# A change to a kernel

A Trainium2 kernel in Tile for eight cores. Each change is traced through the code before it is run; then its result is given, and at the end why.

## The inputs

From the reference program:

~~~python
kernel_name = 'mk_adaln_d1_jaxref_r8_fc2da2'
_drawn_inputs = setup_float32
def setup_float32(seed: int=0):
    np.random.seed(seed)
    _w = jnp.asarray
    def _L0_attn_setup():
        import math
        import jax, jax.numpy as jnp
        import numpy as np
        N_HEADS = 16
        LOCAL_HEADS = 8
        GLOBAL_HEADS = N_HEADS - LOCAL_HEADS
        WINDOW = 32
        NEG_INF = -1e+30
        key = jax.random.key(0)
        ks = jax.random.split(key, 6)
        B, S, E = (1, 512, 128)
        inp = {'hidden_states': jax.random.normal(ks[0], (B, S, E), dtype=jnp.float32), 'Wq': jax.random.normal(ks[1], (E, E), dtype=jnp.float32) * (1.0 / math.sqrt(E)), 'Wk': jax.random.normal(ks[2], (E, E), dtype=jnp.float32) * (1.0 / math.sqrt(E)), 'Wv': jax.random.normal(ks[3], (E, E), dtype=jnp.float32) * (1.0 / math.sqrt(E)), 'Wo': jax.random.normal(ks[4], (E, E), dtype=jnp.float32) * (1.0 / math.sqrt(E)), 'bo': jnp.zeros((E,), dtype=jnp.float32)}
        return inp
    _L0_attn_in = _L0_attn_setup()
    def _L0_ffn_setup():
        import jax, jax.numpy as jnp
        import numpy as np
        E = 16
        H = 128
        F = 256
        TOP_K = 1
        B, S = (2, 128)
        key = jax.random.key(0)
        ks = jax.random.split(key, 7)
        s = 0.02
        return {'hidden_states': jax.random.normal(ks[0], (B, S, H), jnp.float32), 'w_router': jax.random.normal(ks[1], (E, H), jnp.float32) * s, 'gate_up_proj': jax.random.normal(ks[2], (E, H, 2 * F), jnp.float32) * s, 'down_proj': jax.random.normal(ks[3], (E, F, H), jnp.float32) * s, 'w_gate': jax.random.normal(ks[4], (F, H), jnp.float32) * s, 'w_up': jax.random.normal(ks[5], (F, H), jnp.float32) * s, 'w_down': jax.random.normal(ks[6], (H, F), jnp.float32) * s}
    _L0_ffn_in = _L0_ffn_setup()
    _L0_c = _w((lambda *s: np.random.randn(*s).astype(np.float32) * 0.05)(4, 128))
    _L0_wmod = _w((lambda *s: np.random.randn(*s).astype(np.float32) * 0.05)(128, 6 * 128) * 128 ** (-0.5))
    _d = {'L0_attn_hidden_states': _L0_attn_in['hidden_states'], 'L0_attn_Wq': _L0_attn_in['Wq'], 'L0_attn_Wk': _L0_attn_in['Wk'], 'L0_attn_Wv': _L0_attn_in['Wv'], 'L0_attn_Wo': _L0_attn_in['Wo'], 'L0_attn_bo': _L0_attn_in['bo'], 'L0_ffn_w_router': _L0_ffn_in['w_router'], 'L0_ffn_gate_up_proj': _L0_ffn_in['gate_up_proj'], 'L0_ffn_down_proj': _L0_ffn_in['down_proj'], 'L0_ffn_w_gate': _L0_ffn_in['w_gate'], 'L0_ffn_w_up': _L0_ffn_in['w_up'], 'L0_ffn_w_down': _L0_ffn_in['w_down'], 'L0_c': _L0_c, 'L0_wmod': _L0_wmod}
    _x0 = _d['L0_attn_hidden_states']
    _d['L0_attn_hidden_states'] = jax.random.normal(jax.random.fold_in(jax.random.key(0), 1), (4, 1024, 128), dtype=_x0.dtype)
    del _x0
    return _d
def setup_float32(seed=0):
    import zlib
    import numpy as np
    out = dict(_drawn_inputs(seed))
    spreads = {'L0_attn_bo': (0.0, 0.324)}
    factors = {'L0_ffn_w_router': 8.0,
     'L0_ffn_gate_up_proj': 8.0,
     'L0_ffn_down_proj': 8.0,
     'L0_ffn_w_gate': 8.0,
     'L0_ffn_w_up': 8.0,
     'L0_ffn_w_down': 8.0}
    for name, (base, spread) in spreads.items():
        noise = np.random.default_rng([zlib.crc32(name.encode()), seed]).standard_normal(out[name].shape)
        drawn = base * np.exp(spread * noise) if base else spread * noise
        out[name] = jnp.asarray(drawn.astype(out[name].dtype))
    for name, factor in factors.items():
        out[name] = (out[name] * factor).astype(out[name].dtype)
    return out
def setup_inputs():
    return {k: jnp.asarray(v).astype(jnp.bfloat16) for k, v in setup_float32(0).items()}
~~~

## The kernel

This version passes the check below.

~~~python
import numpy as np
import ml_dtypes
import concourse.bass as bass
import concourse.tile as tile
from concourse import mybir
ACT = mybir.ActivationFunctionType
OP = mybir.AluOpType
AX = mybir.AxisListType
ET = mybir.EngineType
F32 = mybir.dt.float32
F16 = mybir.dt.float16
BF = mybir.dt.bfloat16
NEXP = 16
CAP = 48
RSQ8 = 1.0 / np.sqrt(8.0)
def input_shard_spec():
    ab = ("core_a", "core_b")
    return {
        "L0_attn_hidden_states": (ab, None, None),
        "L0_c": (ab, None),
    }
def _band_masks():
    m = np.zeros((2, 128, 496), np.float32)
    kk = (2 * (np.arange(128) % 64) + np.arange(128) // 64)[:, None]
    n = np.arange(80)[None]
    for c in range(2):
        t = 4 * (n // 2) + 2 * c + n % 2
        diag = (kk <= t)[:, :64]
        band = (kk <= t) & (kk >= t - 32)
        m[c, :, 0:192] = np.tile(diag, (1, 3))
        m[c, :, 192:272] = band
        m[c, :, 272:400] = np.tile(band[:, :64], (1, 2))
        m[c, :, 400:432] = np.tile(band[:, 64:80], (1, 2))
    return m.astype(ml_dtypes.bfloat16)
def _consts():
    p = np.arange(128)
    bf = np.zeros((128, 416), np.float32)
    bf[:, 0:128] = np.eye(128)
    bf[:, 128:256] = p[:, None] < p[None, :]
    bf[:, 256:384] = 1.0
    bf[:, 384:400] = 64.0 * (15 - np.arange(16))[None]
    bf[:, 400:416] = (p[:, None] // 8) == np.arange(16)[None]
    col = np.zeros((128, 18), np.float32)
    for j in range(4):
        col[:, j] = ((p % 32) // 8 == j) * RSQ8
    col[:, 4:12] = p[:, None] + 128.0 * np.arange(8)[None]
    col[:, 13] = 1.0
    col[:, 16] = 1.0
    hf = np.zeros((128, 128 + NEXP * CAP), np.float16)
    hf[:, 0:128] = np.eye(128)
    hf[:, 128:] = (64 * np.arange(NEXP)[:, None] + np.arange(CAP)[None]).reshape(1, -1)
    return bf.astype(ml_dtypes.bfloat16), col, hf
def kernel(tc, ins, outs):
    nc = tc.nc
    x = ins["L0_attn_hidden_states"]
    out = outs[0]
    V, S, G, T = nc.vector, nc.scalar, nc.gpsimd, nc.tensor
    cbf_np, col_np, chf_np = _consts()
    masks_d = nc.inline_tensor(_band_masks(), name="bandmasks")
    cbf_d = nc.inline_tensor(cbf_np, name="cbf")
    chf_d = nc.inline_tensor(chf_np, name="chf")
    colc_d = nc.inline_tensor(col_np, name="colc")
    with (
        tc.sbuf_pool(name="w", bufs=1) as W,
        tc.sbuf_pool(name="pt", bufs=8) as PTP,
        tc.sbuf_pool(name="pp", bufs=3) as PP,
        tc.psum_pool(name="ps2", bufs=2) as PS2,
        tc.psum_pool(name="pso", bufs=2) as PSO,
        tc.psum_pool(name="ps1", bufs=2) as PS1,
        tc.manual_schedule(engines={ET.PE, ET.Activation, ET.DVE, ET.Pool, ET.SP}),
    ):
        def sb(shape, dt, name):
            return W.tile(shape, dt, name=name)
        def two(shape, dt, name):
            return PS2.tile(shape, dt, name=name, tag="two")
        def one(shape, dt, name):
            return PS1.tile(shape, dt, name=name, tag="one")
        def obank(shape, dt, name):
            return PSO.tile(shape, dt, name=name, tag="o")
        xa = [sb([128, 4, 128], BF, f"xa{g}") for g in range(2)]
        wqkvo = sb([128, 4, 128], BF, "wqkvo")
        cT = sb([128, 1], BF, "cT")
        wmod = sb([128, 6, 128], BF, "wmod")
        chf = sb([128, 128 + NEXP * CAP], F16, "chf")
        cbf = sb([128, 416], BF, "cbf")
        colc_t = sb([128, 18], F32, "colc")
        mask = sb([128, 496], BF, "mask")
        xq = sb([128, 2, 2, 128], BF, "xq")
        boT = sb([128, 1], BF, "boT")
        wr = sb([16, 128], BF, "wr")
        wgu = sb([128, 4, 128], BF, "wgu")
        wd = sb([128, 256], BF, "wd")
        egu = sb([128, NEXP, 512], BF, "egu")
        edn = sb([128, NEXP, 2, 128], BF, "edn")
        wz = sb([128, 512], BF, "wz")
        V.memset(wz[:], 0.0)
        S.dma_start(out=cT[:], in_=ins["L0_c"].rearrange("o e -> e o"))
        for g in range(2):
            nc.sync.dma_start(
                out=xa[g][:].rearrange("p (b w) e -> p b (w e)", b=2),
                in_=x[0, 512 * g : 512 * g + 512, :].rearrange("(b p w) e -> p b (w e)", b=2, w=2),
            )
            if g == 0:
                S.dma_start(out=wmod[:], in_=ins["L0_wmod"].rearrange("k (j e) -> k j e", j=6))
                G.dma_start(out=chf[:, 0:128], in_=chf_d[:, 0:128])
                G.dma_start(out=cbf[:], in_=cbf_d[:, :])
        for n, k in ((1, "Wk"), (0, "Wq"), (2, "Wv")):
            nc.sync.dma_start(out=wqkvo[:, n, :], in_=ins["L0_attn_" + k][:, :])
        S.preload_act_table(ACT.Exp)
        G.dma_start(out=colc_t[:], in_=colc_d[:, :])
        par = nc.sync.snap(nc.sync.partition_id() % 2)
        nc.sync.dma_start(out=mask[:], in_=masks_d[bass.ds(par, 1), :, :])
        nc.sync.dma_start(
            out=xq[:].rearrange("p s w e -> p s (w e)"),
            in_=x[0].rearrange("(s i c w) e -> i s c (w e)", i=128, c=2, w=2)[:, :, bass.ds(par, 1), :],
        )
        G.dma_start(out=wqkvo[:, 3, :], in_=ins["L0_attn_Wo"][:, :])
        G.dma_start(out=boT[:], in_=ins["L0_attn_bo"].rearrange("(e o) -> e o", o=1))
        G.dma_start(out=wr[:], in_=ins["L0_ffn_w_router"][:, :])
        ident = cbf[:, 0:128]
        tri = cbf[:, 128:256]
        ones = cbf[:, 256:384]
        e64 = cbf[0:1, 384:400]
        idh = chf[:, 0:128]
        iota = chf[:, 128:]
        addv = colc_t[:, 12:18]
        va = [sb([128, 4, 16, 32], BF, f"va{g}") for g in range(2)]
        mhalf = sb([128, 4], F32, "mhalf")
        onesh = sb([1, 256], F16, "onesh")
        onesq = sb([128, 128], F16, "onesq")
        onesm = sb([128, 128], F32, "onesm")
        G.memset(mhalf[:], -0.5)
        V.memset(va[0][:], 0.0)
        V.memset(va[0][:, :, :, 8:9], 1.0)
        par_v = V.snap(V.partition_id() % 2)
        y = [sb([128, 8, 128], BF, f"y{h}") for h in range(2)]
        nt = [sb([128, 8, 4, 8], F16, f"nt{h}") for h in range(2)]
        th = sb([128, 1], F32, "th")
        sc16 = sb([128, 1], F16, "sc16")
        md = sb([128, 6], F32, "md")
        sg = sb([128, 2], F32, "sg")
        mg = sb([128, 2], F32, "mg")
        mdv = md[:].rearrange("p (a b) -> p a b", a=2)
        sa, ca1, ga = md[:, 0:1], md[:, 1:2], md[:, 2:3]
        sbm, cb1, gb = md[:, 3:4], md[:, 4:5], md[:, 5:6]
        xh = [sb([128, 4, 128], F16, f"xh{g}") for g in range(2)]
        st = sb([128, 8, 6], F32, "st")
        mv = sb([128, 8, 2], F32, "mv")
        rs = [sb([128, 4], F32, f"rs{g}") for g in range(2)]
        hT = [sb([128, 512], F16, f"hT{g}") for g in range(2)]
        wT = sb([128, 3, 128], F16, "wT")
        kT = [sb([128, 512], F16, f"kT{g}") for g in range(2)]
        qo = [sb([128, 256], F16, f"qo{g}") for g in range(2)]
        qm = [sb([128, 4, 256], F16, f"qm{g}") for g in range(2)]
        S.activation(th[:], cT[:], ACT.Tanh, scale=0.5)
        def spin(dst, n):
            for _ in range(n):
                T.matmul(dst, wz[:, 0:128], wz[:], start=True, stop=True, skip_group_check=True)
        warm = obank([128, 512], F32, "warm")
        spin(warm[:], 9)
        def stats(g):
            for j in range(4):
                V.bn_stats(st[:, 4 * g + j, :], xa[g][:, j, :])
            for j in range(4):
                V.bn_aggr(mv[:, 4 * g + j, :], st[:, 4 * g + j, :])
            V.tensor_scalar(rs[g][:], mv[:, 4 * g : 4 * g + 4, 1], 1e-5, None, OP.add)
            G.tensor_tensor(rs[g][:], rs[g][:], mhalf[:], OP.pow)
        def xhat(eng, g, j):
            eng.tensor_scalar(xh[g][:, j, :], xa[g][:, j, :], mv[:, 4 * g + j, 0:1], rs[g][:, j : j + 1], OP.subtract, OP.mult)
        stats(0)
        stats(1)
        V.scalar_tensor_tensor(sc16[:], th[:], 1.0, cT[:], OP.add, OP.mult)
        pw = one([128, 3, 128], BF, "pw")
        pm = one([128, 6], F32, "pm")
        for n in (1, 0):
            T.transpose(pw[:, n, :], wqkvo[:, n, :], ident)
        for j in range(6):
            T.matmul(pm[:, j : j + 1], wmod[:, j, :], sc16[:], start=True, stop=True)
        T.transpose(pw[:, 2, :], wqkvo[:, 2, :], ident)
        spin(warm[:], 3)
        V.scalar_tensor_tensor(md[:], pm[:], 0.5, addv, OP.mult, OP.add)
        nmr = sb([128, 1], F32, "nmr")
        V.scalar_tensor_tensor(nmr[:], mv[:, 3, 0:1], -1.0, rs[0][:, 3:4], OP.mult, OP.mult)
        for j in range(3):
            xhat(V, 0, j)
        for n in (1, 0):
            S.copy(
                wT[:, n, :].rearrange("p (r t x) -> p t r x", r=4, t=2),
                pw[:, n, :].rearrange("p (t r x) -> p t r x", t=2, r=4),
            )
        S.copy(wT[:, 2, :], pw[:, 2, :])
        S.activation(xh[0][:, 3, :], xa[0][:, 3, :], ACT.Identity, scale=rs[0][:, 3:4], bias=nmr[:])
        def own(pq):
            return pq.rearrange("p (b h w i c) -> p b h i w c", b=2, h=2, w=2, c=2)
        def qown(g, pq):
            for b in range(2):
                V.tensor_copy(
                    qo[g][:, 128 * b : 128 * b + 128].rearrange("p (h i w) -> p h i w", h=2, w=2),
                    own(pq)[:, b, :, :, :, bass.ds(par_v, 1)].rearrange("p h i w c -> p h i (w c)"),
                )
        def qmask(eng, g, j):
            eng.tensor_scalar(qm[g][:, j, :], qo[g][:], colc_t[:, j : j + 1], None, OP.mult)
        def vaug(g, pv):
            V.tensor_copy(va[g][:, :, :, 0:8], pv[:].rearrange("p j (h d) -> p j h d", d=8))
        def key(t, j):
            return t[:, 128 * (j % 4) : 128 * (j % 4) + 128]
        def tok(t):
            return t.rearrange("p (h w i) -> p w h i", h=2, w=2)
        def px_(t):
            return t.rearrange("p w (h i) -> p w h i", h=2)
        def vmm(g, pv):
            for j in range(4):
                T.matmul(pv[:, j, :], key(hT[g][:], j), wT[:, 2, :], start=True, stop=True)
        pxs = [one([128, 2, 128], F16, "px") for b in range(2)]
        for b in range(2):
            for w in range(2):
                T.transpose(pxs[b][:, w, :], xh[0][:, 2 * b + w, :], idh)
        for b in range(2):
            V.tensor_scalar(tok(hT[0][:, 256 * b : 256 * b + 256]), px_(pxs[b][:]), ca1, sa, OP.mult, OP.add)
        spin(warm[:], 1)
        pk0, pq0 = one([128, 512], F32, "pk0"), one([128, 512], F32, "pq0")
        for p, n in ((pq0, 0), (pk0, 1)):
            for b in range(2):
                T.matmul(p[:, 256 * b : 256 * b + 256], wT[:, n, :], hT[0][:, 256 * b : 256 * b + 256], start=True, stop=True)
        xhat(V, 1, 0)
        xhat(V, 1, 1)
        qown(0, pq0[:])
        S.copy(kT[0][:], pk0[:])
        for j in (2, 3):
            qmask(V, 0, j)
        xhat(V, 1, 2)
        xhat(V, 1, 3)
        pv0 = obank([128, 4, 128], F32, "pv0")
        vmm(0, pv0)
        spin(warm[:], 2)
        nc.sync.dma_start(out=wgu[:, 0:2, :], in_=ins["L0_ffn_w_gate"].rearrange("(a p) h -> p a h", p=128))
        nc.sync.dma_start(out=wgu[:, 2:4, :], in_=ins["L0_ffn_w_up"].rearrange("(a p) h -> p a h", p=128))
        nc.sync.dma_start(out=wd[:], in_=ins["L0_ffn_w_down"][:, :])
        nc.sync.dma_start(out=chf[:, 128:], in_=chf_d[:, 128:])
        for q in range(4):
            nc.sync.dma_start(
                out=egu[:, 4 * q : 4 * q + 4, :],
                in_=ins["L0_ffn_gate_up_proj"][4 * q : 4 * q + 4].rearrange("e h f -> h e f"),
            )
            if q % 2:
                r = q // 2
                nc.sync.dma_start(
                    out=edn[:, 8 * r : 8 * r + 8],
                    in_=ins["L0_ffn_down_proj"][8 * r : 8 * r + 8].rearrange("e (a p) h -> p e a h", p=128),
                )
        G.memset(onesh[:], 1.0)
        G.memset(onesq[:], 1.0)
        G.memset(onesm[:], 1.0 / 128.0)
        G.memset(va[1][:], 0.0)
        G.memset(va[1][:, :, :, 8:9], 1.0)
        for h in range(2):
            G.memset(y[h][:], 0.0)
        def chunks(h):
            j0 = 4 * h
            dg3 = []
            c = 192
            for k, j in enumerate((j0, j0 + 1, j0 + 3)):
                q0 = 64 * (j - j0)
                dg3.append((j, q0, 64, 64 * k))
                if q0 + 64 < 256:
                    dg3.append((j, q0 + 64, 192 - q0, c))
                    c += 192 - q0
            dg1 = [(u, j0 + 2, 128, 64, 64 * u) for u in range(2)] + [(u, j0 + 2, 192, 64, 128 + 64 * u) for u in range(2)]
            glob = {u: ("g3", 512, [(u,) + t for t in dg3]) for u in range(2)}
            loc0 = [(u, j0 + k, 64 * k, 80, 240 * u + 80 * k) for u in range(2) for k in range(3)]
            loc1 = [(u, j0 + 3, 192, 64, 64 * u) for u in range(2)]
            if h:
                loc1 += [(u, 3, 0, 16, 128 + 16 * u) for u in range(2)]
            l0, l1 = ("l0", 480, loc0), ("l1", 160 if h else 128, loc1)
            gm = ("g1", 256, dg1)
            if h == 0:
                return [l0, l1, glob[0], gm, glob[1]]
            full = {(u, k): ("gf", 512, [(u, 2 * k, 0, 256, 0), (u, 2 * k + 1, 0, 256, 256)]) for u in range(2) for k in range(2)}
            return [full[0, 0], full[0, 1], l0, l1, glob[0], gm, glob[1], full[1, 0], full[1, 1]]
        def scores(h, ch, rp, nspin=0):
            kind, width, items = ch
            ps = two([128, 2, 512], F32, "ps")
            loc = kind[0] == "l"
            spin(ps[:, 0, :], nspin)
            for u, j, q0, n, c0 in items:
                for rr in range(2):
                    r = 2 * rp + rr
                    rows = slice(32 * r, 32 * r + 32)
                    T.matmul(
                        ps[:, rr, c0 : c0 + n],
                        key(kT[j // 4][rows, :], j),
                        qm[h][rows, (2 if loc else 0) + u, q0 : q0 + n],
                        start=True,
                        stop=True,
                        tile_position=(32 * r, 0),
                        skip_group_check=True,
                    )
            return ps
        def expmask(h, ch, ps):
            kind, width, items = ch
            pt = PTP.tile([128, 2, 512], BF, name="pt", tag="pt")
            S.activation(pt[:, :, :width], ps[:, :, :width], ACT.Exp)
            return pt
        def domask(h, ch, pt):
            kind, width, items = ch
            eng = G if h and kind[0] == "g" else V
            if kind == "g3":
                eng.tensor_mul(pt[:, :, 0:192], pt[:, :, 0:192], mask[:, 0:192].unsqueeze(1).to_broadcast([128, 2, 192]))
            elif kind == "g1":
                eng.tensor_mul(pt[:, :, 0:128], pt[:, :, 0:128], mask[:, 0:128].unsqueeze(1).to_broadcast([128, 2, 128]))
            elif kind == "l0":
                for rr in range(2):
                    pv_ = pt[:, rr, :480].rearrange("p (m n) -> p m n", m=6)
                    eng.tensor_mul(pv_, pv_, mask[:, 192:272].unsqueeze(1).to_broadcast([128, 6, 80]))
            elif kind == "l1":
                mk = mask[:, 272 : 272 + width]
                eng.tensor_mul(pt[:, :, :width], pt[:, :, :width], mk.unsqueeze(1).to_broadcast([128, 2, width]))
        O = {}
        started = set()
        def pvmm(h, ch, pts):
            kind, width, items = ch
            t = 1 if kind[0] == "l" else 0
            if (h, t) not in O:
                O[h, t] = obank([128, 2, 256], F32, "po")
            po = O[h, t]
            for u, j, q0, n, c0 in items:
                for r in range(4):
                    T.matmul(
                        po[32 * r : 32 * r + 32, u, q0 : q0 + n],
                        va[j // 4][:, j % 4, 8 * t + 2 * r + u, :],
                        pts[r // 2][:, r % 2, c0 : c0 + n],
                        start=(h, t, r) not in started,
                        stop=False,
                        tile_position=(0, 32 * r),
                        skip_group_check=True,
                    )
                    started.add((h, t, r))
        def norm(h, t, us=(0, 1)):
            for k in ([us] if len(us) == 2 else [us]):
                u0, nu = k[0], len(k)
                xt = PP.tile([128, 2, 8, 32], F32, name="xt", tag="xt")
                V.transpose(xt[:, u0 : u0 + nu].rearrange("p u b x -> p (u b x)"), O[h, t][:, u0 : u0 + nu, :].rearrange("p u n -> p (u n)"))
                rl = PP.tile([128, 2, 8], F32, name="rl", tag="rl")
                V.reciprocal(rl[:, u0 : u0 + nu], xt[:, u0 : u0 + nu, :, 8])
                dst = nt[h][:, :, 2 * t + u0 : 2 * t + u0 + nu, :].rearrange("p b u d -> p u b d")
                V.tensor_mul(dst, xt[:, u0 : u0 + nu, :, 0:8], rl[:, u0 : u0 + nu].unsqueeze(3).to_broadcast([128, nu, 8, 8]))
        woh = sb([128, 128], F16, "woh")
        woT = sb([128, 128], F16, "woT")
        bogf = sb([128, 1], F32, "bogf")
        brow = sb([1, 128], F16, "brow")
        wrT = sb([128, 16], F32, "wrT")
        wrp = sb([128, 16], F32, "wrp")
        wrc = sb([128, 16], F32, "wrc")
        cB = sb([128, 16], F32, "cB")
        wds = sb([128, 256], BF, "wds")
        wgT = sb([128, 6, 128], BF, "wgT")
        dg = sb([128, 3, 128], F16, "dg")
        cbB = sb([128, 2, 128], F32, "cbB")
        gbB = sb([128, 128], BF, "gbB")
        eds = sb([128, NEXP, 2, 128], BF, "eds")
        bog = sb([128, 1], F16, "bog")
        def gates():
            V.tensor_scalar(sg[:], mdv[:, :, 2], 0.0, 2.0, OP.is_ge, OP.mult)
            V.tensor_scalar(sg[:], sg[:], -1.0, None, OP.add)
            V.tensor_mul(mg[:], sg[:], mdv[:, :, 2])
            V.tensor_scalar(mg[:], mg[:], 0.25, None, OP.max)
            V.tensor_mul(mdv[:, :, 2], sg[:], mg[:])
        def prep_a():
            G.tensor_scalar(
                woh[:].rearrange("p (r t x) -> p t r x", r=4, t=2),
                wqkvo[:, 3, :].rearrange("p (t r x) -> p t r x", t=2, r=4),
                ga,
                None,
                OP.mult,
            )
            G.tensor_tensor(bog[:], boT[:], ga, OP.mult)
            G.tensor_scalar(wds[:], wd[:], gb, 0.5, OP.mult, OP.mult)
            for k, v in enumerate((cb1, sbm, gb)):
                G.tensor_scalar(dg[:, k, :], idh, v, 0.5 if k == 2 else 1.0, OP.mult, OP.mult)
        def prep_b():
            pz = one([128, 512], F32, "pz")
            pzh = pz[:].bitcast(F16)
            pzb = pz[:].bitcast(BF)
            T.transpose(pzh[:, 0:128], woh[:], idh)
            T.transpose(pzb[:, 256:272], wr[:], ident[0:16, 0:16])
            T.matmul(pz[0:1, 256:384], bog[:], idh, start=True, stop=True)
            V.tensor_copy(woT[:], pzh[:, 0:128])
            V.tensor_copy(wrT[:], pzb[:, 256:272])
            V.tensor_copy(brow[:], pz[0:1, 256:384])
            V.tensor_scalar(wrp[:], wrT[:], cb1, None, OP.mult)
        def prep_c():
            pz = one([128, 2, 16], F32, "pz")
            T.matmul(pz[:, 0, :], onesm[:], wrp[:], start=True, stop=True)
            T.matmul(pz[:, 1, :], sbm.to_broadcast([128, 128]), wrT[:], start=True, stop=True)
            V.tensor_sub(wrc[:], wrp[:], pz[:, 0, :])
            V.tensor_copy(cB[:], pz[:, 1, :])
        def prep_d():
            pz = one([128, 6, 128], BF, "pz")
            for n in range(4):
                T.transpose(pz[:, n, :], wgu[:, n, :], ident)
            for n in range(2):
                T.transpose(pz[:, 4 + n, :], wds[:, 128 * n : 128 * n + 128], ident)
            V.tensor_copy(wgT[:], pz[:])
        def prep_e():
            pz = one([128, 3, 128], F32, "pz")
            T.matmul(pz[:], onesq[:], dg[:], start=True, stop=True)
            V.tensor_copy(cbB[:], pz[:, 0:2, :])
            V.tensor_copy(gbB[:], pz[:, 2, :])
        def edscale(k):
            G.tensor_tensor(
                eds[:, 2 * k : 2 * k + 2].rearrange("p e a h -> p (e a) h"),
                edn[:, 2 * k : 2 * k + 2].rearrange("p e a h -> p (e a) h"),
                gbB[:].unsqueeze(1).to_broadcast([128, 4, 128]),
                OP.mult,
            )
        mine = [sb([128, 2, 128], BF, f"mine{h}") for h in range(2)]
        def post(h):
            tail = h == 1
            attnT = sb([128, 256], F16, f"attnT{h}")
            V.transpose(attnT[:], nt[h][:].rearrange("p b s d -> p (b s d)"))
            aw = attnT[:].rearrange("p (i w) -> p w i", w=2)
            yield
            def residual(px1, first):
                for w in range(2):
                    T.matmul(px1[:, w, :], ident, xq[:, h, w, :], start=(first and w == 0), stop=False, skip_group_check=True)
                for w in range(2):
                    T.matmul(px1[:, w, :], onesh[:, 0:128], brow[:], start=False, stop=False, skip_group_check=True)
                for w in range(2):
                    T.matmul(px1[:, w, :], aw[:, w, :], woT[:], start=False, stop=False, skip_group_check=True)
            pxx = one([128, 4, 128], F32, "pxx")
            for w in range(2):
                T.matmul(pxx[:, w, :], xq[:, h, w, :], ident, start=(w == 0), stop=False, skip_group_check=True)
            T.matmul(pxx[:, 0:2, :], brow[:], onesh[:], start=False, stop=False, skip_group_check=True)
            T.matmul(pxx[:, 0:2, :], woT[:], aw, start=False, stop=False, skip_group_check=True)
            px1 = pxx[:, 2:4, :]
            residual(px1, False)
            x1T = sb([128, 2, 128], F32, f"x1T{h}")
            S.copy(x1T[:], pxx[:, 0:2, :])
            st2 = sb([128, 2, 6], F32, f"st2{h}")
            mv2 = sb([128, 2, 2], F32, f"mv2{h}")
            for w in range(2):
                V.bn_stats(st2[:, w, :], px1[:, w, :])
            for w in range(2):
                V.bn_aggr(mv2[:, w, :], st2[:, w, :])
            rs2 = sb([128, 2], F32, f"rs2{h}")
            V.tensor_scalar(rs2[:], mv2[:, :, 1], 1e-5, None, OP.add)
            G.tensor_tensor(rs2[:], rs2[:], mhalf[:, 0:2], OP.pow)
            xc = sb([128, 2, 128], F32, f"xc{h}")
            for w in range(2):
                V.scalar_tensor_tensor(xc[:, w, :], px1[:, w, :], mv2[:, w, 0:1], cbB[:, 0, :], OP.subtract, OP.mult)
            yield
            misc = one([128, 512], F32, "misc")
            pl = misc[:, 0:32].rearrange("p (w e) -> p w e", w=2)
            pp = misc[:, 32:64].rearrange("p (w e) -> p w e", w=2)
            for w in range(2):
                T.matmul(pl[:, w, :], x1T[:, w, :], wrc[:], start=(w == 0), stop=True, skip_group_check=True)
            T.matmul(pp[:], ones[0:1, :], e64.unsqueeze(1).to_broadcast([1, 2, 16]), start=False, stop=False, skip_group_check=True)
            lg = sb([128, 2, 16], F32, f"lg{h}")
            for w in range(2):
                V.scalar_tensor_tensor(lg[:, w, :], pl[:, w, :], rs2[:, w : w + 1], cB[:], OP.mult, OP.add)
            mx = sb([128, 2], F32, f"mx{h}")
            V.reduce_max(mx[:], lg[:], axis=AX.X)
            oh = sb([128, 2, 16], BF, f"oh{h}")
            V.tensor_tensor(oh[:], lg[:], mx[:].unsqueeze(2).to_broadcast([128, 2, 16]), OP.is_ge)
            sc2 = sb([128, 2], F32, f"sc2{h}")
            S.activation(sc2[:], mx[:], ACT.Tanh, scale=0.5)
            h2t = sb([128, 2, 128], F16, f"h2t{h}")
            for w in range(2):
                V.scalar_tensor_tensor(h2t[:, w, :], xc[:, w, :], rs2[:, w : w + 1], cbB[:, 1, :], OP.mult, OP.add)
            yield
            T.matmul(pp[:], tri, oh[:], start=False, stop=False, skip_group_check=True)
            T.matmul(pp[:, 1, :], ones, oh[:, 0, :], start=False, stop=False, skip_group_check=True)
            pht = misc[:, 256:384].bitcast(F16).rearrange("p (w t) -> p w t", w=2)
            for w in range(2):
                T.transpose(pht[:, w, :], h2t[:, w, :], idh)
            V.tensor_scalar(sc2[:], sc2[:], 1.0, 0.5, OP.add, OP.mult)
            sl = sb([128, 2, 16], F32, f"sl{h}")
            V.tensor_mul(sl[:], pp[:], oh[:])
            slot = sb([128, 2], F32, f"slot{h}")
            V.reduce_max(slot[:], sl[:], axis=AX.X)
            slh = sb([128, 2], F16, f"slh{h}")
            V.tensor_copy(slh[:], slot[:])
            dsp = sb([128, 2, NEXP * CAP], F16, f"dsp{h}")
            for w in range(2):
                V.tensor_scalar(dsp[:, w, :], iota, slot[:, w : w + 1], sc2[:, w : w + 1], OP.is_equal, OP.mult)
            h2b = sb([128, 2, 128], BF, f"h2b{h}")
            S.copy(h2b[:], pht)
            yield
            pss = one([128, 2, 128], F32, "pss")
            for w in range(2):
                T.matmul(pss[:, w, :], slh[:, w : w + 1].to_broadcast([128, 128]), idh, start=True, stop=True)
            slr = sb([128, 2, 128], F16, f"slr{h}")
            (S.copy if tail else V.tensor_copy)(slr[:], pss[:])
            h2f = h2b[:].rearrange("p w t -> p (w t)")
            hs = sb([128, 2, 256], BF, f"hs{h}")
            def shared(a):
                pgs = (two if tail else one)([128, 2, 256], F32, "pgs")
                for m in range(2):
                    T.matmul(pgs[:, m, :], wgT[:, 2 * m + a, :], h2f, start=True, stop=True)
                silu(hs[:, a, :], pgs[:, 0, :], pgs[:, 1, :], [128, 256])
            def silu(dst, gate, up, shape):
                if tail:
                    se = PP.tile(shape, BF, name="se", tag="se")
                    S.activation(se[:], gate, ACT.Silu)
                    V.scalar_tensor_tensor(dst, up, 2.0, se[:], OP.mult, OP.mult)
                else:
                    tt = PP.tile(shape, BF, name="tt", tag="tt")
                    S.activation(tt[:], gate, ACT.Tanh, scale=0.5)
                    t1 = PP.tile(shape, F32, name="t1", tag="t1")
                    V.scalar_tensor_tensor(t1[:], tt[:], 1.0, gate, OP.add, OP.mult)
                    V.tensor_mul(dst, t1[:], up)
            xg = sb([128, NEXP * CAP], BF, f"xg{h}")
            def gather(k):
                cols = slice(0, 384) if k == 0 else slice(384, 768)
                pg = one([128, 384], F32, "pg")
                for w in range(2):
                    T.matmul(pg[:], h2t[:, w, :], dsp[:, w, cols], start=(w == 0), stop=(w == 1))
                if tail and k:
                    S.copy(xg[:, cols], pg[:])
                else:
                    V.tensor_copy(xg[:, cols], pg[:])
            cmb = sb([128, 8, 256], BF, f"cmb{h}")
            def mkcmb(g):
                V.tensor_scalar(cmb[:, g, :], slr[:].rearrange("p w t -> p (w t)"), colc_t[:, 4 + g : 5 + g], None, OP.is_equal)
            shared(0)
            yield
            gather(0)
            yield
            shared(1)
            yield
            gather(1)
            yield
            pcs = []
            def sdown():
                pc = obank([128, 2, 128], F32, "pc")
                pcs.append(pc)
                residual(pc, True)
                for w in range(2):
                    for a in range(2):
                        T.matmul(
                            pc[:, w, :],
                            hs[:, a, 128 * w : 128 * w + 128],
                            wgT[:, 4 + a, :],
                            start=False,
                            stop=False,
                            skip_group_check=True,
                        )
            def gateup(pgu, n0, n):
                for ee in range(n):
                    k = n0 + ee
                    for f in range(4):
                        T.matmul(
                            pgu[f // 2][:, f % 2, CAP * ee : CAP * ee + CAP],
                            egu[:, 15 - k, 128 * f : 128 * f + 128],
                            xg[:, CAP * k : CAP * k + CAP],
                            start=True,
                            stop=True,
                            skip_group_check=True,
                        )
            def down(py, he, n0, n):
                for ee in range(n):
                    k = n0 + ee
                    for a in range(2):
                        T.matmul(
                            py[64 * (k % 2) : 64 * (k % 2) + CAP, ee // 2, :],
                            he[:, a, CAP * ee : CAP * ee + CAP],
                            (eds if tail else edn)[:, 15 - k, a, :],
                            start=(a == 0),
                            stop=(a == 1),
                            skip_group_check=True,
                        )
                for hf in range(2):
                    ps_ = slice(64 * hf, 64 * hf + CAP)
                    yd = y[h][ps_, n0 // 2 : (n0 + n) // 2, :]
                    if tail:
                        S.copy(yd, py[ps_])
                    else:
                        V.tensor_mul(yd, py[ps_], gbB[ps_].unsqueeze(1).to_broadcast([CAP, n // 2, 128]))
            def combine(g0, g1):
                pc = pcs[0]
                for g in range(g0, g1):
                    for w in range(2):
                        T.matmul(
                            pc[:, w, :], cmb[:, g, 128 * w : 128 * w + 128], y[h][:, g, :], start=False, stop=False, skip_group_check=True
                        )
            if not tail:
                mkcmb(0), mkcmb(1)
                prev = None
                for b in range(8):
                    tb = one([128, 512], F32, "tb")
                    gt = tb[:, 0:192].rearrange("p (f n) -> p f n", f=2)
                    up = tb[:, 192:384].rearrange("p (f n) -> p f n", f=2)
                    gateup((gt, up), 2 * b, 2)
                    he = PP.tile([128, 2, 2 * CAP], BF, name="he", tag="he")
                    silu(he[:], gt, up, [128, 2, 2 * CAP])
                    if b == 0:
                        sdown()
                    if 2 <= b < 8:
                        mkcmb(b)
                    if prev:
                        down(prev[0][:, 384:512].unsqueeze(1), prev[1], 2 * b - 2, 2)
                    if b > 1:
                        combine(b - 2, b - 1)
                    prev = (tb, he)
                    yield
                down(prev[0][:, 384:512].unsqueeze(1), prev[1], 14, 2)
                combine(6, 7)
                yield
                combine(7, 8)
            else:
                hes = {}
                def batch(b):
                    pgu = two([128, 2, 512], F32, "pgu")
                    gt, up = (pgu[:, m, 0:384].rearrange("p (f n) -> p f n", f=2) for m in range(2))
                    gateup((gt, up), 4 * b, 4)
                    hes[b] = PP.tile([128, 2, 4 * CAP], BF, name="he4", tag="he4")
                    silu(hes[b][:], gt, up, [128, 2, 4 * CAP])
                batch(0)
                mkcmb(0), mkcmb(1)
                sdown()
                for b in range(1, 4):
                    batch(b)
                    mkcmb(2 * b), mkcmb(2 * b + 1)
                    py = one([128, 2, 128], F32, "py")
                    down(py, hes[b - 1], 4 * b - 4, 4)
                    if b > 1:
                        combine(2 * b - 4, 2 * b - 2)
                py = one([128, 2, 128], F32, "py")
                down(py, hes[3], 12, 4)
                combine(4, 6)
                combine(6, 8)
            yield
            (S.copy if tail else V.tensor_copy)(mine[h][:], pcs[0][:])
            yield
        every = [sb([128, 8, 2, 128], BF, f"every{h}") for h in range(2)]
        def send(h):
            with tc.collective(replica_groups=[list(range(8))], shared_outs=[every[h][:]], sems=1) as cc:
                (recv,) = cc.sems
                cc.remote_dma_broadcast_einops(every[h][:], mine[h][:], remote_sem=recv, repeat="R p w e -> S p R w e")
                cc.wait_inc(recv, 16, acquire=[every[h][:]])
            for k in range(2):
                eng = (nc.sync, nc.scalar)[k if h else 0]
                eng.dma_start(
                    out=out[2 * k : 2 * k + 2, 512 * h : 512 * h + 512, :].rearrange("b (i c w) e -> i b (c w e)", i=128, c=2, w=2),
                    in_=every[h][:, 4 * k : 4 * k + 4].rearrange("p (b c) w e -> p b (c w e)", b=2),
                )
        def step0():
            for j in (0, 1):
                qmask(V, 0, j)
            vaug(0, pv0)
        def step1():
            gates()
        def step2():
            p = one([128, 4, 128], F16, "px1")
            for j in range(4):
                T.transpose(p[:, j, :], xh[1][:, j, :], idh)
            for b in range(2):
                S.activation(
                    tok(hT[1][:, 256 * b : 256 * b + 256]), px_(p[:, 2 * b : 2 * b + 2, :]), ACT.Identity, scale=ca1, bias=sa
                )
            prep_a()
        def step4():
            pq = one([128, 512], F32, "pq1")
            T.matmul(pq[:], wT[:, 0, :], hT[1][:], start=True, stop=True)
            qown(1, pq[:])
            for j in range(4):
                qmask(V, 1, j)
        def step5():
            pk = one([128, 512], F32, "pk1")
            T.matmul(pk[:], wT[:, 1, :], hT[1][:], start=True, stop=True)
            V.tensor_copy(kT[1][:], pk[:])
        def step6():
            pv1 = one([128, 4, 128], F32, "pv1")
            vmm(1, pv1)
            vaug(1, pv1)
        steps = {0: step0, 1: step1, 2: step2, 4: step4, 5: step5, 6: step6, 8: prep_b, 9: prep_c, 10: prep_e, 11: prep_d}
        pairs = [(h, ch) for h in range(2) for ch in chunks(h)]
        pa = post(0)
        done = []
        state = {"ek": 0, "a": False}
        def pv_pop(k):
            h, ch = pairs[k]
            pvmm(h, ch, done[k])
            if ch[0] == "l1":
                norm(h, 1)
            if h == 0 and k == 4:
                norm(0, 0)
                state["a"] = True
        slots = [(k, h, ch, rp) for k, (h, ch) in enumerate(pairs) for rp in range(2)]
        nxt = scores(slots[0][1], slots[0][2], 0)
        for i, (k, h, ch, rp) in enumerate(slots):
            ps = nxt
            if rp == 0:
                done.append([])
            done[k].append(expmask(h, ch, ps))
            if i + 1 < len(slots):
                nxt = scores(*slots[i + 1][1:], 2 if i < 12 else 1)
            if rp == 0 and k >= 2:
                pv_pop(k - 2)
            if i in steps:
                steps[i]()
            domask(h, ch, done[k][-1])
            if i >= 12 and state["ek"] < 8:
                edscale(state["ek"])
                state["ek"] += 1
            if state["a"]:
                next(pa, None)
        S.preload_act_table(ACT.Silu)
        pv_pop(len(pairs) - 2)
        pv_pop(len(pairs) - 1)
        norm(1, 0)
        pb = post(1)
        next(pb)
        next(pb)
        for _ in pa:
            pass
        send(0)
        for _ in pb:
            pass
        send(1)
~~~

## The check

Each version is built for the chip and then run in the instruction-level simulator with its race detector on. The run must end, and the outputs must be finite and agree with the reference within bounds. A version can fail by a data race, a semaphore race, a deadlock, NaN or inf, wrong values, a read of memory that it has not written, or a refusal by the build. The simulator fills memory that was never written with NaN and refuses most reads of bytes that still belong to an earlier tile. Tile gives a tile its slot at its first write; tiles of one tag take their slots in the order in which the code first writes them, while other ready work may be reordered; a deadlock over slots is found when the kernel is built.

## Change 1, to the kernel above

~~~diff
--- before.py
+++ after.py
@@ -20,17 +20,16 @@
         "L0_c": (ab, None),
     }
 def _band_masks():
-    m = np.zeros((2, 128, 496), np.float32)
+    m = np.zeros((2, 128, 304), np.float32)
     kk = (2 * (np.arange(128) % 64) + np.arange(128) // 64)[:, None]
     n = np.arange(80)[None]
     for c in range(2):
         t = 4 * (n // 2) + 2 * c + n % 2
-        diag = (kk <= t)[:, :64]
         band = (kk <= t) & (kk >= t - 32)
-        m[c, :, 0:192] = np.tile(diag, (1, 3))
-        m[c, :, 192:272] = band
-        m[c, :, 272:400] = np.tile(band[:, :64], (1, 2))
-        m[c, :, 400:432] = np.tile(band[:, 64:80], (1, 2))
+        m[c, :, 0:64] = (kk <= t)[:, :64]
+        m[c, :, 64:144] = band
+        m[c, :, 144:272] = np.tile(band[:, :64], (1, 2))
+        m[c, :, 272:304] = np.tile(band[:, 64:80], (1, 2))
     return m.astype(ml_dtypes.bfloat16)
 def _consts():
     p = np.arange(128)
@@ -65,7 +64,8 @@
         tc.sbuf_pool(name="pt", bufs=8) as PTP,
         tc.sbuf_pool(name="pp", bufs=3) as PP,
         tc.psum_pool(name="ps2", bufs=2) as PS2,
-        tc.psum_pool(name="pso", bufs=2) as PSO,
+        tc.psum_pool(name="pso", bufs=1) as PSO,
+        tc.psum_pool(name="pss", bufs=1) as PSS,
         tc.psum_pool(name="ps1", bufs=2) as PS1,
         tc.manual_schedule(engines={ET.PE, ET.Activation, ET.DVE, ET.Pool, ET.SP}),
     ):
@@ -75,6 +75,8 @@
             return PS2.tile(shape, dt, name=name, tag="two")
         def one(shape, dt, name):
             return PS1.tile(shape, dt, name=name, tag="one")
+        def spare(shape, dt, name):
+            return PSS.tile(shape, dt, name=name, tag="spare")
         def obank(shape, dt, name):
             return PSO.tile(shape, dt, name=name, tag="o")
         xa = [sb([128, 4, 128], BF, f"xa{g}") for g in range(2)]
@@ -84,7 +86,7 @@
         chf = sb([128, 128 + NEXP * CAP], F16, "chf")
         cbf = sb([128, 416], BF, "cbf")
         colc_t = sb([128, 18], F32, "colc")
-        mask = sb([128, 496], BF, "mask")
+        mask = sb([128, 304], BF, "mask")
         xq = sb([128, 2, 2, 128], BF, "xq")
         boT = sb([128, 1], BF, "boT")
         wr = sb([16, 128], BF, "wr")
@@ -156,7 +158,7 @@
         def spin(dst, n):
             for _ in range(n):
                 T.matmul(dst, wz[:, 0:128], wz[:], start=True, stop=True, skip_group_check=True)
-        warm = obank([128, 512], F32, "warm")
+        warm = spare([128, 512], F32, "warm")
         spin(warm[:], 9)
         def stats(g):
             for j in range(4):
@@ -255,7 +257,7 @@
         G.memset(va[1][:, :, :, 8:9], 1.0)
         for h in range(2):
             G.memset(y[h][:], 0.0)
-        def chunks(h):
+        def groups(h):
             j0 = 4 * h
             dg3 = []
             c = 192
@@ -265,76 +267,83 @@
                 if q0 + 64 < 256:
                     dg3.append((j, q0 + 64, 192 - q0, c))
                     c += 192 - q0
-            dg1 = [(u, j0 + 2, 128, 64, 64 * u) for u in range(2)] + [(u, j0 + 2, 192, 64, 128 + 64 * u) for u in range(2)]
-            glob = {u: ("g3", 512, [(u,) + t for t in dg3]) for u in range(2)}
-            loc0 = [(u, j0 + k, 64 * k, 80, 240 * u + 80 * k) for u in range(2) for k in range(3)]
-            loc1 = [(u, j0 + 3, 192, 64, 64 * u) for u in range(2)]
+            def pair(kind, items):
+                return (kind, [[(2 * rp + rr,) + it for it in items for rr in range(2)] for rp in range(2)])
+            glob = [pair("g3", [(u,) + t for t in dg3]) for u in range(2)]
+            l0 = pair("l0", [(u, j0 + k, 64 * k, 80, 240 * u + 80 * k) for u in range(2) for k in range(3)])
+            w1 = 160 if h else 128
+            l1 = [(2 * rp + rr, u, j0 + 3, 192, 64, w1 * rp + 64 * u) for rp in range(2) for u in range(2) for rr in range(2)]
             if h:
-                loc1 += [(u, 3, 0, 16, 128 + 16 * u) for u in range(2)]
-            l0, l1 = ("l0", 480, loc0), ("l1", 160 if h else 128, loc1)
-            gm = ("g1", 256, dg1)
+                l1 += [(2 * rp + rr, u, 3, 0, 16, w1 * rp + 128 + 16 * u) for rp in range(2) for u in range(2) for rr in range(2)]
+            g1 = [
+                (2 * rp + rr, u, j0 + 2, 128 + 64 * o, 64, 256 * o + 128 * rp + 64 * u)
+                for o in range(2)
+                for rp in range(2)
+                for u in range(2)
+                for rr in range(2)
+            ]
+            loc = [l0, ("l1", [l1])]
             if h == 0:
-                return [l0, l1, glob[0], gm, glob[1]]
-            full = {(u, k): ("gf", 512, [(u, 2 * k, 0, 256, 0), (u, 2 * k + 1, 0, 256, 256)]) for u in range(2) for k in range(2)}
-            return [full[0, 0], full[0, 1], l0, l1, glob[0], gm, glob[1], full[1, 0], full[1, 1]]
-        def scores(h, ch, rp, nspin=0):
-            kind, width, items = ch
+                return loc + [glob[0], ("g1", [g1]), glob[1]]
+            full = [
+                [pair("gf", [(u, 2 * k, 0, 256, 0), (u, 2 * k + 1, 0, 256, 256)]) for k in range(2)] for u in range(2)
+            ]
+            return loc + full[0] + [glob[0], ("g1", [g1]), glob[1]] + full[1]
+        def width(unit):
+            return max(it[5] + it[4] for it in unit)
+        def scores(h, kind, unit):
             ps = two([128, 2, 512], F32, "ps")
-            loc = kind[0] == "l"
-            spin(ps[:, 0, :], nspin)
-            for u, j, q0, n, c0 in items:
-                for rr in range(2):
-                    r = 2 * rp + rr
-                    rows = slice(32 * r, 32 * r + 32)
-                    T.matmul(
-                        ps[:, rr, c0 : c0 + n],
-                        key(kT[j // 4][rows, :], j),
-                        qm[h][rows, (2 if loc else 0) + u, q0 : q0 + n],
-                        start=True,
-                        stop=True,
-                        tile_position=(32 * r, 0),
-                        skip_group_check=True,
-                    )
+            for r, u, j, q0, n, c0 in unit:
+                rows = slice(32 * r, 32 * r + 32)
+                T.matmul(
+                    ps[:, r % 2, c0 : c0 + n],
+                    key(kT[j // 4][rows, :], j),
+                    qm[h][rows, (2 if kind[0] == "l" else 0) + u, q0 : q0 + n],
+                    start=True,
+                    stop=True,
+                    tile_position=(32 * r, 0),
+                    skip_group_check=True,
+                )
             return ps
-        def expmask(h, ch, ps):
-            kind, width, items = ch
+        def expo(unit, ps):
             pt = PTP.tile([128, 2, 512], BF, name="pt", tag="pt")
-            S.activation(pt[:, :, :width], ps[:, :, :width], ACT.Exp)
+            w = width(unit)
+            S.activation(pt[:, :, :w], ps[:, :, :w], ACT.Exp)
             return pt
-        def domask(h, ch, pt):
-            kind, width, items = ch
+        def domask(h, kind, unit, pt):
+            w = width(unit)
             eng = G if h and kind[0] == "g" else V
-            if kind == "g3":
-                eng.tensor_mul(pt[:, :, 0:192], pt[:, :, 0:192], mask[:, 0:192].unsqueeze(1).to_broadcast([128, 2, 192]))
-            elif kind == "g1":
-                eng.tensor_mul(pt[:, :, 0:128], pt[:, :, 0:128], mask[:, 0:128].unsqueeze(1).to_broadcast([128, 2, 128]))
+            if kind in ("g3", "g1"):
+                m = 3 if kind == "g3" else 4
+                v = pt[:, :, 0 : 64 * m].rearrange("p a (m n) -> p a m n", m=m)
+                eng.tensor_mul(v, v, mask[:, 0:64].unsqueeze(1).unsqueeze(1).to_broadcast([128, 2, m, 64]))
             elif kind == "l0":
-                for rr in range(2):
-                    pv_ = pt[:, rr, :480].rearrange("p (m n) -> p m n", m=6)
-                    eng.tensor_mul(pv_, pv_, mask[:, 192:272].unsqueeze(1).to_broadcast([128, 6, 80]))
+                v = pt[:, :, :480].rearrange("p a (m n) -> p a m n", m=6)
+                eng.tensor_mul(v, v, mask[:, 64:144].unsqueeze(1).unsqueeze(1).to_broadcast([128, 2, 6, 80]))
             elif kind == "l1":
-                mk = mask[:, 272 : 272 + width]
-                eng.tensor_mul(pt[:, :, :width], pt[:, :, :width], mk.unsqueeze(1).to_broadcast([128, 2, width]))
+                v = pt[:, :, :w].rearrange("p a (m n) -> p a m n", m=2)
+                mk = mask[:, 144 : 144 + w // 2]
+                eng.tensor_mul(v, v, mk.unsqueeze(1).unsqueeze(1).to_broadcast([128, 2, 2, w // 2]))
         O = {}
         started = set()
-        def pvmm(h, ch, pts):
-            kind, width, items = ch
+        def pvmm(h, kind, units, pts):
             t = 1 if kind[0] == "l" else 0
             if (h, t) not in O:
                 O[h, t] = obank([128, 2, 256], F32, "po")
             po = O[h, t]
-            for u, j, q0, n, c0 in items:
-                for r in range(4):
-                    T.matmul(
-                        po[32 * r : 32 * r + 32, u, q0 : q0 + n],
-                        va[j // 4][:, j % 4, 8 * t + 2 * r + u, :],
-                        pts[r // 2][:, r % 2, c0 : c0 + n],
-                        start=(h, t, r) not in started,
-                        stop=False,
-                        tile_position=(0, 32 * r),
-                        skip_group_check=True,
-                    )
-                    started.add((h, t, r))
+            items = [(it, pts[x]) for x, unit in enumerate(units) for it in unit]
+            items.sort(key=lambda a: (a[0][1], a[0][2], a[0][3], a[0][0]))
+            for (r, u, j, q0, n, c0), pt in items:
+                T.matmul(
+                    po[32 * r : 32 * r + 32, u, q0 : q0 + n],
+                    va[j // 4][:, j % 4, 8 * t + 2 * r + u, :],
+                    pt[:, r % 2, c0 : c0 + n],
+                    start=(h, t, r) not in started,
+                    stop=False,
+                    tile_position=(0, 32 * r),
+                    skip_group_check=True,
+                )
+                started.add((h, t, r))
         def norm(h, t, us=(0, 1)):
             for k in ([us] if len(us) == 2 else [us]):
                 u0, nu = k[0], len(k)
@@ -525,14 +534,13 @@
             shared(0)
             yield
             gather(0)
+            gather(1)
             yield
             shared(1)
-            yield
-            gather(1)
             yield
             pcs = []
             def sdown():
-                pc = obank([128, 2, 128], F32, "pc")
+                pc = spare([128, 2, 128], F32, "pc")
                 pcs.append(pc)
                 residual(pc, True)
                 for w in range(2):
@@ -673,41 +681,49 @@
             pv1 = one([128, 4, 128], F32, "pv1")
             vmm(1, pv1)
             vaug(1, pv1)
-        steps = {0: step0, 1: step1, 2: step2, 4: step4, 5: step5, 6: step6, 8: prep_b, 9: prep_c, 10: prep_e, 11: prep_d}
-        pairs = [(h, ch) for h in range(2) for ch in chunks(h)]
+        steps = {0: step0, 1: step1, 2: step2, 3: step4, 4: step5, 5: step6, 6: prep_b, 7: prep_c, 8: prep_e, 9: prep_d}
+        grp = [(h,) + g for h in range(2) for g in groups(h)]
+        slots = [(k, x) for k, (h, kind, units) in enumerate(grp) for x in range(len(units))]
+        last = {k: i for i, (k, x) in enumerate(slots)}
         pa = post(0)
-        done = []
-        state = {"ek": 0, "a": False}
-        def pv_pop(k):
-            h, ch = pairs[k]
-            pvmm(h, ch, done[k])
-            if ch[0] == "l1":
+        done = [[] for _ in grp]
+        state = {"ek": 0, "a": False, "pv": 0}
+        def pv_pop():
+            k = state["pv"]
+            state["pv"] += 1
+            h, kind, units = grp[k]
+            pvmm(h, kind, units, done[k])
+            if kind == "l1":
                 norm(h, 1)
-            if h == 0 and k == 4:
+            if k == 4:
                 norm(0, 0)
                 state["a"] = True
-        slots = [(k, h, ch, rp) for k, (h, ch) in enumerate(pairs) for rp in range(2)]
-        nxt = scores(slots[0][1], slots[0][2], 0)
-        for i, (k, h, ch, rp) in enumerate(slots):
+        def sc_(i):
+            k, x = slots[i]
+            return scores(grp[k][0], grp[k][1], grp[k][2][x])
+        nxt = sc_(0)
+        for i, (k, x) in enumerate(slots):
+            h, kind, units = grp[k]
             ps = nxt
-            if rp == 0:
-                done.append([])
-            done[k].append(expmask(h, ch, ps))
+            pt = expo(units[x], ps)
+            done[k].append(pt)
             if i + 1 < len(slots):
-                nxt = scores(*slots[i + 1][1:], 2 if i < 12 else 1)
-            if rp == 0 and k >= 2:
-                pv_pop(k - 2)
+                nxt = sc_(i + 1)
+            if last[state["pv"]] <= i - 2:
+                pv_pop()
             if i in steps:
                 steps[i]()
-            domask(h, ch, done[k][-1])
-            if i >= 12 and state["ek"] < 8:
+            domask(h, kind, units[x], pt)
+            if i >= 10 and state["ek"] < 8:
                 edscale(state["ek"])
                 state["ek"] += 1
             if state["a"]:
                 next(pa, None)
+            if i < 17:
+                spin(warm[:], 1)
         S.preload_act_table(ACT.Silu)
-        pv_pop(len(pairs) - 2)
-        pv_pop(len(pairs) - 1)
+        while state["pv"] < len(grp):
+            pv_pop()
         norm(1, 0)
         pb = post(1)
         next(pb)
~~~

### Trace

1. Hunks in diff order.
- `_band_masks`: the table shrinks from 496 to 304 columns: diag 0:64, band 64:144, l1 blocks 144:304.
- Pools: `pso` goes from 2 to 1 buffer; new PSUM pool `pss` with 1 buffer, tag "spare", helper `spare`.
- `mask` tile becomes [128, 304].
- `warm` moves from `obank` to `spare`.
- `chunks` becomes `groups`: units carry `r`; l1 and g1 merge both `rp` halves into one unit; h=1 starts with the local groups.
- `scores`, `expo`, `domask`, `pvmm` take units; masks are broadcast over two middle dims.
- `post`: `gather(1)` moves next to `gather(0)`, one `yield` goes; `pc` moves from `obank` to `spare`.
- Driver loop: new `steps` numbering, `last` table, `pv_pop` by state, edscale from i=10, and `spin(warm[:], 1)` at the end of each trip with i < 17.

2. Mask contents. For g3 the old three copies of diag become a broadcast of `mask[:, 0:64]` over m=3, covering 0:192. For g1, `64 * m` with m=4 covers 0:256, which is o=0: q0=128 against j0+2, the diagonal block, for both rp and both u. The o=1 blocks at 256:512 are fully visible. For l0, band 64:144 repeats over six 80-column blocks. For l1 at h=1, w = 320 and w//2 = 160, so the slice is 144:304, in bounds: two 64s, then two 16s. At h=0, w = 256 and the slice is 144:272. The values agree, and each operand has one partition dim and three free dims, in SBUF. Closed.

3. PSUM space. `ps2` has tiles of [128, 2, 512] F32, two banks each, two buffers: 4 banks. `pso` 1, `pss` 1, `ps1` 2. The sum is 8 of 8. SBUF shrinks by 192 BF columns. Closed.

4. Slot list. h=0: l0 has 2 units, l1 1, g3 2, g1 1, g3 2: 8 slots, i=0..7. h=1: l0 2, l1 1, gf 2, gf 2, g3 2, g1 1, g3 2, gf 2, gf 2: 16 slots. Total 24. `last` for k=0..13 is 1, 2, 4, 5, 7, 9, 10, 12, 14, 16, 17, 19, 21, 23.

5. Pops, by `if last[state["pv"]] <= i - 2`. At i=3, 1 <= 1 pops k=0. At i=4, 2 <= 2 pops k=1, with `norm(0, 1)`. At i=5, 4 <= 3 is false. At i=6, k=2. At i=7, 5 <= 5 pops k=3. At i=8, 7 <= 6 is false. At i=9, k=4 pops, `norm(0, 0)` runs and `state["a"] = True`. Then k=5 at i=11, 6 at 12, 7 at 14, 8 at 16, 9 at 18, 10 at 19, 11 at 21, 12 at 23; k=13 goes in the trailing loop. The index stays at most 13.

6. Does the single "o" slot cycle? The tiles in order are pv0, O[0,1], O[0,0], O[1,1], O[1,0]. pv0 is read by `vaug(0, pv0)` at i=0, before O[0,1] is written at i=3. O[0,1] is read by `norm(0, 1)` at i=4, before O[0,0] at i=6. O[0,0] is read by `norm(0, 0)` at i=9, before O[1,1] at i=11. `norm(1, 1)` at i=12 precedes O[1,0] at i=14. Putting the local groups first for h=1 is what makes this work. Closed.

7. The pt ring has 8 buffers. At i=11 the unpopped tiles are units 8, 9, 10 and 11, so 4. The later trips stay below 8. Closed.

8. Operand readiness for the compressed `steps`. h=1 scores first issue at i=7 (for slot 8). `qm[1]` is written by step4 at i=3, `kT[1]` by step5 at i=4, `va[1]` by step6 at i=5. The post needs `woT` (prep_b, i=6), `wrc` (i=7), `cbB` (prep_e, i=8), `wgT` (prep_d, i=9). prep_d is traced at i=9 ahead of `shared(0)`, and edscale from i=10 follows `gbB` at i=8. Closed.

9. The "spare" slot has one buffer and holds `warm`, then `pc` of h=0, then `pc` of h=1. Is the last access of `warm` ahead of the first write of `pc`? `post(0)` is advanced by `next(pa, None)` once per trip from i=9.
- call 1 (i=9): attnT.
- call 2 (i=10): pxx, up to `xc`.
- call 3 (i=11): misc, up to `h2t`.
- call 4 (i=12): up to `h2b`.
- call 5 (i=13): pss, `shared(0)`.
- call 6 (i=14): `gather(0)`, `gather(1)`.
- call 7 (i=15): `shared(1)`.
- call 8 (i=16): `pcs = []`, then b=0 with `gateup`, `silu` and `if b == 0: sdown()`.
So `pc = spare(...)` gets its first write, `residual(pc, True)`, at i=16.

10. The tail of the same trip reads `if state["a"]: next(pa, None)` and after it `if i < 17: spin(warm[:], 1)`. At i=16 the condition holds, so one more matmul into `warm` is coded after the residual, shared-down and other `pc` matmuls. Removing the yield between `shared(1)` and `gather(1)` pulled `sdown` one trip earlier; with the old yield it would have fallen at i=17, after the last spin.

11. Consequence. The slot can go to `pc` only once `warm` is released, and its release depends on all accessors, including the spin of i=16. Both are matmuls on TensorE, and `tc.manual_schedule(engines={ET.PE, ...})` names PE, so the written order holds there. The first `pc` matmul waits for a release behind a later matmul on its own queue: a cycle with one buffer. Could a reorder hoist the spin? Only if PE were left to the scheduler, and the manual schedule names it. Nothing else can supply a second "spare" slot. This is a slot deadlock, which the build finds.

12. Second `pc`: `post(1)` runs its `sdown` after `for _ in pa: pass`, whose last `pc` access is the copy into `mine[0]`. That order would be fine.

13. A further question: row tiles sharing a PSUM bank. In `scores` the bank is `r % 2` and the tile position is `(32 * r, 0)`. Formerly one unit held r = 2rp and 2rp+1, hence one row tile per bank. The merged l1 and g1 units issue r=0,1,0,1,2,3,2,3, so rows 0 and 64 both write bank 0 of one `ps`. The Trainium skill's page "PSUM — Partial Sum Buffer" says that writes from different row tiles into one bank × quadrant can collide and must be kept apart in software. TensorE queue order alone is not shown to do that. This is a real exposure, but it arises only when the kernel runs, after the build.

14. `pvmm` sorts by (u, j, q0, r) and takes each item's own pt, so `started` still gives one start per quadrant of the bank; r=0..3 write different 32-partition quadrants. Both u halves share a bank with start only on the first. Closed.

15. Weighing. The cycle on the "spare" slot at i=16 follows from the printed counts and meets the build first. The row-tile bank conflict of step 13 would come second, at run time. The forecast is a deadlock over the one-buffer spare pool between the last `spin(warm[:], 1)` and `sdown`'s `pc`.

Verdict before the run: it deadlocks (chance of passing: 8 in 100).

### Result

The version deadlocked.

~~~text
concourse.bass_interp.DeadlockException: Deadlock detected!
Tile pc_913 (needed by I-914, InstMatmult from kernel.py::434) is waiting for a slot of tag 'spare' of pool 'pss' (bufs=1); all of that tag's slots are held by warm_189.
If the tiles on a line above must be live at the same time, raise bufs= for their tag or give some of them another tag.
Core 0, ins I-915, InstMatmult from kernel.py::434 deadlocked waiting for instruction I-914, InstMatmult from kernel.py::434 to start in instruction I-915
Core 0, ins I-916, InstMatmult from kernel.py::436 deadlocked waiting for instruction I-914, InstMatmult from kernel.py::434 to start in instruction I-916
Core 0, ins I-916, InstMatmult from kernel.py::436 deadlocked waiting for instruction I-915, InstMatmult from kernel.py::434 to start in instruction I-916
Core 0, ins I-917, InstMatmult from kernel.py::436 deadlocked waiting for instruction I-916, InstMatmult from kernel.py::436 to start in instruction I-917
Core 0, ins I-918, InstMatmult from kernel.py::438 deadlocked waiting for instruction I-917, InstMatmult from kernel.py::436 to start in instruction I-918
Core 0, ins I-918, InstMatmult from kernel.py::438 deadlocked waiting for instruction I-916, InstMatmult from kernel.py::436 to start in instruction I-918
Core 0, ins I-919, InstMatmult from kernel.py::438 deadlocked waiting for instruction I-918, InstMatmult from kernel.py::438 to start in instruction I-919
Core 0, ins I-920, InstMatmult from kernel.py::548 deadlocked waiting for instruction I-919, InstMatmult from kernels/tile_own_b
~~~

## Trying a fix

Steps 9 to 11 found it: pc_913, needed by I-914, waits for the one 'spare' slot of pool 'pss' held by warm_189, because `if i < 17:` codes the spin of i=16 behind `sdown`. The last spin must come at i=15.

~~~diff
--- before.py
+++ after.py
@@ -720,5 +720,5 @@
             if state["a"]:
                 next(pa, None)
-            if i < 17:
+            if i < 16:
                 spin(warm[:], 1)
         S.preload_act_table(ACT.Silu)
~~~

With `if i < 16:` the last access of `warm` is the spin of i=15, and `sdown` first writes `pc` in the trip of i=16, so the wait points backwards on TensorE. PSUM stays at 8 of 8 banks, and the second `pc` follows the copy into `mine[0]`. The remaining risk is a fault hidden so far, chiefly the merged l1 and g1 units, where rows 0 and 64 share a bank; their columns are disjoint, so values should hold. Chance of passing: 82 in 100.

The patched version failed with a data race.

~~~text
concourse.bass_interp.WorkerRaceCondition: Worker process crashed during simulation: 1 (exit code 1), 2 (exit code 1), 3 (exit code 1), 4 (exit code 1), 5 (exit code 1), 6 (exit code 1), 7 (exit code 1), 8 (exit code 1)
Worker 1 raised bass_rust.PsumBankConflict: PSUM bank conflict (core 0): PE WRITE(ps_346) and the earlier PE WRITE(ps_346) both use PSUM bank 0, partitions 0-31, and nothing orders them: the earlier instruction is PE instruction #128 and engine PE is only synchronized with PE instructions through #96. PSUM collision: two Tensor Engine matmuls from different row tiles (stationary operands at SBUF partitions 0 and 64, tiling mode 32x128) write the same PSUM bank quadrant (partitions 0-127 and 0-127) without ordering. The PE array runs different row tiles of one tiling mode concurrently; on trn2  [cut]
[cut]
~~~

### A second try, on top of the first

The slot deadlock is gone; the bank fault it hid, which step 13 named, now shows. PE writes `ps_346` in bank 0, partitions 0-31, from stationary operands at partitions 0 and 64, ordered only through #96 while the earlier write is #128; the message is cut after that. A merged `l1` or `g1` unit runs r = 0 to 3 into `ps[:, r % 2, ...]`, so r and r + 2 share a bank, and queue order does not part them. Four row tiles need four banks. A repair must give each `r // 2` its own `ps` tile. The tag "two" has two slots, and `expo(i)` is coded before `sc_(i + 1)`, so both come free. One `pt` and one mask product per merged unit stay. Both `l1` and `g1` pass through `scores` and are mended together.

~~~diff
--- before.py
+++ after.py
@@ -293,9 +293,11 @@
             return max(it[5] + it[4] for it in unit)
         def scores(h, kind, unit):
-            ps = two([128, 2, 512], F32, "ps")
+            halves = {}
             for r, u, j, q0, n, c0 in unit:
+                if r // 2 not in halves:
+                    halves[r // 2] = two([128, 2, 512], F32, "ps")
                 rows = slice(32 * r, 32 * r + 32)
                 T.matmul(
-                    ps[:, r % 2, c0 : c0 + n],
+                    halves[r // 2][:, r % 2, c0 : c0 + n],
                     key(kT[j // 4][rows, :], j),
                     qm[h][rows, (2 if kind[0] == "l" else 0) + u, q0 : q0 + n],
@@ -305,9 +307,13 @@
                     skip_group_check=True,
                 )
-            return ps
-        def expo(unit, ps):
+            return list(halves.values())
+        def expo(kind, unit, pss):
             pt = PTP.tile([128, 2, 512], BF, name="pt", tag="pt")
             w = width(unit)
-            S.activation(pt[:, :, :w], ps[:, :, :w], ACT.Exp)
+            def part(t, q):
+                v = t[:, :, :w].rearrange("p a (o q n) -> p a o q n", o=2 if kind == "g1" else 1, q=len(pss))
+                return v[:, :, :, q, :]
+            for q, ps in enumerate(pss):
+                S.activation(part(pt, q), part(ps, q), ACT.Exp)
             return pt
         def domask(h, kind, unit, pt):
@@ -706,5 +712,5 @@
             h, kind, units = grp[k]
             ps = nxt
-            pt = expo(units[x], ps)
+            pt = expo(kind, units[x], ps)
             done[k].append(pt)
             if i + 1 < len(slots):
~~~

Each bank of a `ps` tile now takes one row tile, and a reused slot waits for the exponential of its last tile. PSUM stays at 8 banks. The exponentials cover exactly what each half wrote: 128 or 160 columns for l1, two runs of 128 for g1. A merged unit holds both slots, yet its predecessor's exponential is coded first, so no cycle forms. The risks are the five-dimensional view and a further fault hidden in the later part. Chance of passing: 84 in 100.

The patched version passed the check.

The first run confirms that `if i < 16:` ends the slot deadlock; the last confirms that separate `ps` tiles clear the bank fault. Both are cures; the patched version was not run on a chip. Given up are the spin of i=16, the single exponential per merged unit and a free second "two" slot. "so values should hold" is false: disjoint columns do not avert a collision. "must come at i=15" is too strong: a restored yield ahead of `sdown` would put `pc` after the spin of i=16. "Four row tiles need four banks" and "A repair must give" are too strong as well: row tiles may share a bank where something beyond queue order orders their writes.

## Why change 1 failed

A tile's slot passes on only after all its accessors, and with one buffer each of them on the engine of the next tile's first write must be coded before that write, if that engine is kept in written order. Message and code give this. `warm` was protected before by two `obank` buffers and no use in the slot loop.

The second rule: different row tiles of one tiling mode must not write one PSUM bank × quadrant unordered, and Tile adds nothing to queue order between two such matmuls into one tile. The run and step 13's page give it. One `rp` per unit protected these banks before.

On a chip. The build stops while the instructions are being ordered, so no program exists and nothing reaches a chip.

The trace in hindsight. The forecast was right, and by the real cause. Steps 9 to 11 decided it, and step 11's inference that no reordering rescues the slot held. Step 13 was right as well: once the deadlock was gone, its two row tiles in one PSUM bank were the next fault that the check reported. The patched version mends both and keeps the merged units.

To carry over. When a long-lived warm-up tile is moved into a one-buffer tag shared with a later tile, count the generator's yields to find the trip of the later tile's first write, and check that the last access to the warm-up tile is coded before it. When units are merged, recount the row tiles that write each PSUM bank.
